# A change to a kernel

A Trainium2 kernel in raw Bass. Each change is traced through the code before it is run; then its result is given, and at the end why.

## The inputs

From the reference program:

~~~python
kernel_name = 'mk_seq_postln_d1_jaxref_r8_ee2948'
_drawn_inputs = setup_inputs
def setup_inputs(seed: int=0):
    np.random.seed(seed)
    _w = jnp.asarray
    def _L0_attn_setup():
        import jax, jax.numpy as jnp
        import numpy as np
        D_MODEL = 128
        N_HEADS = 16
        SEQ_LEN = 256
        BATCH = 4
        D_HEAD = D_MODEL // N_HEADS
        key = jax.random.key(seed)
        ks = jax.random.split(key, 5)
        s = 1.0 / np.sqrt(D_MODEL)
        x = jax.random.normal(ks[0], (BATCH, SEQ_LEN, D_MODEL), dtype=jnp.float32)
        W_qkv = jax.random.uniform(ks[1], (3 * D_MODEL, D_MODEL), jnp.float32, -s, s)
        b_qkv = jax.random.uniform(ks[2], (3 * D_MODEL,), jnp.float32, -s, s)
        W_o = jax.random.uniform(ks[3], (D_MODEL, D_MODEL), jnp.float32, -s, s)
        b_o = jax.random.uniform(ks[4], (D_MODEL,), jnp.float32, -s, s)
        return {'x': x, 'W_qkv': W_qkv, 'b_qkv': b_qkv, 'W_o': W_o, 'b_o': b_o}
    _L0_attn_in = _L0_attn_setup()
    def _L0_ffn_setup():
        import jax, jax.numpy as jnp
        import numpy as np
        B, T, D = (2, 256, 128)
        DCD = 512
        RET = 128
        NEXP = 512
        NKEYS = 64
        H = 4
        KPH = 8
        key = jax.random.key(seed)
        ks = jax.random.split(key, 10)
        s = lambda k, shape, scale: jax.random.normal(k, shape, jnp.float32) * scale
        return {'hidden_states': jax.random.normal(ks[0], (B, T, D), jnp.float32), 'Wg': s(ks[1], (D, DCD), 0.02), 'bg': jnp.zeros((DCD,), jnp.float32), 'Wu': s(ks[2], (D, DCD), 0.02), 'bu': jnp.zeros((DCD,), jnp.float32), 'Wd': s(ks[3], (DCD, D), 0.02), 'bd': jnp.zeros((D,), jnp.float32), 'Wq': s(ks[4], (D, RET * H), 0.02), 'keys': s(ks[5], (H, NKEYS, 2, RET // 2), 0.02), 'down_embed': s(ks[6], (NEXP, D), 0.02), 'up_embed': s(ks[7], (NEXP, D), 0.02)}
    _L0_ffn_in = _L0_ffn_setup()
    _d = {'L0_attn_x': _L0_attn_in['x'], 'L0_attn_W_qkv': _L0_attn_in['W_qkv'], 'L0_attn_b_qkv': _L0_attn_in['b_qkv'], 'L0_attn_W_o': _L0_attn_in['W_o'], 'L0_attn_b_o': _L0_attn_in['b_o'], 'L0_ffn_Wg': _L0_ffn_in['Wg'], 'L0_ffn_bg': _L0_ffn_in['bg'], 'L0_ffn_Wu': _L0_ffn_in['Wu'], 'L0_ffn_bu': _L0_ffn_in['bu'], 'L0_ffn_Wd': _L0_ffn_in['Wd'], 'L0_ffn_bd': _L0_ffn_in['bd'], 'L0_ffn_Wq': _L0_ffn_in['Wq'], 'L0_ffn_keys': _L0_ffn_in['keys'], 'L0_ffn_down_embed': _L0_ffn_in['down_embed'], 'L0_ffn_up_embed': _L0_ffn_in['up_embed']}
    _x0 = _d['L0_attn_x']
    _d['L0_attn_x'] = jax.random.normal(jax.random.fold_in(jax.random.key(seed), 1), (4, 1024, 128), dtype=_x0.dtype)
    del _x0
    return _d
def setup_inputs(seed=0):
    import zlib
    import numpy as np
    out = dict(_drawn_inputs(seed))
    spreads = {'L0_ffn_bg': (0.0, 0.8), 'L0_ffn_bu': (0.0, 0.8), 'L0_ffn_bd': (0.0, 0.1)}
    factors = {'L0_ffn_Wg': 4.416,
     'L0_ffn_Wu': 4.35,
     'L0_ffn_Wd': 3.949,
     'L0_ffn_Wq': 8.0,
     'L0_ffn_keys': 8.0,
     'L0_ffn_down_embed': 7.049,
     'L0_ffn_up_embed': 7.42}
    for name, (base, spread) in spreads.items():
        noise = np.random.default_rng([zlib.crc32(name.encode()), seed]).standard_normal(out[name].shape)
        drawn = base * np.exp(spread * noise) if base else spread * noise
        out[name] = jnp.asarray(drawn.astype(out[name].dtype))
    for name, factor in factors.items():
        out[name] = (out[name] * factor).astype(out[name].dtype)
    return out
~~~

## The kernel

This version passes the check below. Parts that the changes do not touch are left out, as marked.

~~~python
from contextlib import ExitStack
import concourse.bass as bass
from concourse import mybir
F32 = mybir.dt.float32
BF16 = mybir.dt.bfloat16
U32 = mybir.dt.uint32
ALU = mybir.AluOpType
ACT = mybir.ActivationFunctionType
AX = mybir.AxisListType
P = 128
BATCH, SEQ, D = 4, 1024, 128
HEADS, DH = 16, 8
TOKENS = BATCH * SEQ
TILES = TOKENS // P
CHUNK = 512
CHUNKS = TOKENS // CHUNK
TPC = CHUNK // P
HG = 4
GH = HEADS // HG
GROUPS = BATCH * HG
PARTS = 3
SPLIT_ROWS = PARTS * PARTS * DH
M_ROW = SPLIT_ROWS
VW = DH + 1
# ... lines 25 to 32 left out
SM_SCALE = float(DH) ** -0.5
# ... lines 34 to 37 left out
for _half, _tiles in ((0, (0, 1)), (0, (2, 3)), (1, (0, 1)), (1, (2, 3)), (1, (4, 5)), (1, (6, 7))):
    _at, _off = [], 0
    for _j in _tiles:
        _q0 = max(P * _j, CHUNK * _half)
        _w = CHUNK * (_half + 1) - _q0
# ... lines 43 to 49 left out
DIAG_UNITS = [k for k, (h, at, w) in enumerate(UNITS) if at[0][0] >= 4 * h]
SPG = NU * GH
MPG = len(DIAG_UNITS) * GH
MAXC = []
for _i in range(SEQ // P - 1, -1, -1):
    _end = P * (_i + 1)
    for _part, (_c0, _c1) in enumerate([(0, CHUNK), (CHUNK, _end)] if _end > CHUNK else [(0, _end)]):
        for _hh in range(GH):
            MAXC.append((_i, _part, _hh, _c0, _c1))
CPG = len(MAXC)
AHEAD = 20
GROUP_ORDER = "psxxxpxxsxxsxsxpxspxxsxxpxxxspxxssxxsxpxsxxxsxpxxxsxspsxxsxpxxsxsxxsxpxxsxpxsxsxsxsx"
CARRIED = 4
# ... lines 63 to 68 stand in the diff
M_STEPS = 6
NCAND = 2 * KPH + 2 * (KPH - 2)
PE_ORDER = ("out3-1 hid1+1 sim3+1 sum+2 mix0 exp0+1 hid2+1 hid3+1 exp1+1 exp2+1 mix1 out0 out1 mix2 exp3+1 "
             "turn+2 mix3 sim0+2 out2 sim1+2 hid0+2 sim2+2").split()
ACT_ORDER = ("g0+1 cs2+1 sq-1 g1+1 e4 sp+2 e5 cs3+1 d0+1 g2+1 g3+1 d1+1 x0+1 e6 l0+1 e7 d2+1 d3+1 xt+2 e0+1 "
# ... lines 74 to 78 left out
def step_of(word):
    name = word.rstrip("+-0123456789")
    rest = word[len(name):]
    at = next((i for i, ch in enumerate(rest) if ch in "+-"), len(rest))
    return name, int(rest[:at]) if at else None, int(rest[at:]) if at < len(rest) else 0
# ... lines 84 to 101 left out
def by_dve(n):
    return sum(item[0] == "up" for item in RING_ITEMS[:n + 1])
def wait_alone(eng, signal, value, done):
    if not isinstance(value, int):
        value = eng.to_reg(value)
# ... lines 107 to 113 stand in the diff
    r_scr = nc.dram_tensor("r_scr", [BATCH, P, P], F32).ap()
    with ExitStack() as ctx:
        def sb(name, shape, dt=F32):
            return ctx.enter_context(nc.sbuf_tensor(name, shape, dt))
        def sem(name):
            return ctx.enter_context(nc.semaphore(name))
        ps = ctx.enter_context(nc.psum_tensor("ps", [P, 8, 512], F32))
# ... lines 121 to 133 left out
        bo_col = sb("bo_col", [P, 1])
# ... lines 135 to 137 left out
        x_loaded = [sem(f"x_loaded{u}") for u in range(2)]
# ... lines 139 to 145 left out
        xT_ready = sem("xT_ready")
        xT_read = sem("xT_read")
        qk_ready = sem("qk_ready")
        v_ready = sem("v_ready")
        q_read = sem("q_read")
        v_read = sem("v_read")
# ... lines 152 to 159 stand in the diff
        mrow_loaded = [sem(f"mrow_loaded{u}") for u in range(2)]
        mx_ready = sem("mx_ready")
        mx_read = sem("mx_read")
        m_chain = sem("m_chain")
        m_stored = sem("m_stored")
        v_staged = sem("v_staged")
        s_ready = sem("s_ready")
# ... lines 167 to 169 left out
        o_read = sem("o_read")
        o_stored = [sem(f"o_stored{h}") for h in range(2)]
        xb_made = sem("xb_made")
# ... lines 173 to 210 left out
        x_chunks = x.rearrange("b (h t p) d -> (b h) p t d", h=SEQ // CHUNK, p=P)
        out_chunks = out.rearrange("b (h t p) d -> (b h) p t d", h=SEQ // CHUNK, p=P)
        xbT = sb("xbT", [P, CHUNKS, CHUNK])
        dn = sb("dn", [P, BATCH, P])
        attO = sb("attO", [P, 2, CHUNK])
        rcpB = sb("rcpB", [P, 2, CHUNK])
        Os = sb("Os", [P, 2, CHUNK])
        def load_dens(eng, b):
            for g in range(HG):
                src = o_scr[b * HG + g].rearrange("(h r) t -> h r t", r=32)[:, DH, :].rearrange("h (k t) -> h k t", t=P)
                eng.dma_start(dn[32 * g:32 * g + 32, b, :], src).then_inc(dn_loaded, 16)
        def load_att(eng, c):
            b, u = divmod(c, 2)
            rows = o_scr[b * HG:(b + 1) * HG].rearrange("g (h r) t -> (g h) r t", r=32)
            eng.dma_start(attO[:, u, :], rows[:, 0:DH, CHUNK * u:CHUNK * (u + 1)]).then_inc(att_loaded[u], 16)
            each = r_scr[b].rearrange("(h k) t -> h (k t)", k=SEQ // P)[:, CHUNK * u:CHUNK * (u + 1)]
# ... lines 227 to 233 stand in the diff
            return q_scr[bass.ds(b * HG, HG), :, s, :, CHUNK * u:CHUNK * (u + 1)].rearrange("n h d t -> (n h) d t")
        def k_part(b, u, s):
            return k_scr[bass.ds(b * HG, HG), :, s, :, CHUNK * u:CHUNK * (u + 1)].rearrange("n h d t -> (n h) d t")
# ... lines 237 to 254 stand in the diff
            wqkv_nat = sa("wqkv_nat", [P, 3, P])
            wo_nat = sa("wo_nat", [P, P])
            down_nat = sa("down_nat", [P, FC, D])
            wq_nat = sa("wq_nat", [P, F])
# ... lines 259 to 261 left out
            xin = sa("xin", [P, 2, TPC, D])
            xT = sa("xT", [P, 2, CHUNK])
            qf = sa("qf", [P, 2, 2, CHUNK])
            rf = sa("rf", [P, 2, 2, CHUNK])
# ... lines 266 to 272 stand in the diff
                    sp.dma_start(wo_nat[:], W_o).then_inc(prep_loaded, 16)
                    sp.wait_ge(kbd_zeroed, 1)
                    for p in range(2):
                        for h in range(RH):
# ... lines 277 to 281 left out
                    sp.dma_start(Wd_sb[:], Wd.rearrange("(c p) d -> p c d", p=P)).then_inc(wts_loaded, 16)
                    sp.dma_start(up_sb[:], up.rearrange("(c p) d -> p c d", p=P)).then_inc(wts_loaded, 16)
                    for i, bias in enumerate((bg, bu)):
                        sp.dma_start(bgu[:, i, :], bias.rearrange("(c p) -> p c", p=P),
# ... lines 286 to 295 stand in the diff
                    sp.wait_ge(wts_loaded, 16 * 7)
                @block.gpsimd
                def _(pool):
                    pool.memset(ident[:], 0.0).then_inc(consts_made, 1)
                    pool.wait_ge(consts_made, 1)
                    pool.affine_select(out=ident[:], in_=ident[:], compare_op=ALU.not_equal, fill=1.0, base=0,
                                       pattern=[[1, P]], channel_multiplier=-1).then_inc(consts_made, 1)
                    pool.memset(kbdT[:], 0.0).then_inc(kbd_zeroed, 1)
                    pool.memset(vaug[:], 1.0).then_inc(consts_made, 1)
                    pool.memset(mhalf[:], -0.5)
# ... lines 306 to 328 stand in the diff
                    bqkv = b_qkv.rearrange("(w p) -> p w", w=3)
                    act.dma_start(bqk[:], bqkv[:, 0:2], allow_slow_non_contiguous=True).then_inc(wqkv_loaded, 16)
                    act.dma_start(bo_col[:], b_o.rearrange("(p o) -> p o", o=1),
                                  allow_slow_non_contiguous=True).then_inc(wqkv_loaded, 16)
                    act.dma_start(bv_row[:], b_qkv.rearrange("(w d) -> w d", w=3)[2:3, :].broadcast_to([P, D])).then_inc(wqkv_loaded, 16)
                    for u in range(2):
                        act.dma_start(xin[:, u, :, :], x_chunks[u]).then_inc(x_loaded[u], 16)
                    def turned_weights(n, bank, dst):
                        act.wait_ge(wT_ready, n)
                        src = ps[:, bank, 0:dst.free_size()]
                        if len(dst.shape) == 3:
                            src = src.rearrange("p (a b) -> p a b", b=P)
                        act.activation(dst, src, ACT.Copy).then_inc(wT_read, 1)
# ... lines 342 to 367 stand in the diff
                @block.tensor
                def _(pe):
                    pe.wait_ge(consts_made, 2)
                    pe.wait_ge(wqkv_loaded, 64)
                    for w in range(3):
                        mm = pe.transpose(ps[:, 0, P * w:P * (w + 1)], wqkv_nat[:, w, :], ident[:])
                    mm.then_inc(wT_ready, 1)
                    pe.wait_ge(wT_read, 1)
                    def turn(b, u):
                        n = 2 * b + u
                        pe.wait_ge(x_loaded[u], 16 * b + 16)
                        pe.wait_ge(xT_read, n + 1)
                        for t in range(TPC):
                            mm = pe.transpose(ps[:, u, P * t:P * (t + 1)], xin[:, u, t, :], ident[:])
                        mm.then_inc(xT_ready, 1)
                    def project(b, u):
                        n = 2 * b + u
                        pe.wait_ge(xT_read, n + 1 + FREE)
                        for w in range(2):
                            pe.wait_ge(q_read, 2 * n + w + 1)
                            pe.matmul(ps[:, 2 + 2 * w + u, :], WqkvT[:, w, :], xT[:, u, :],
                                      start=True, stop=True).then_inc(qk_ready, 1)
                        pe.wait_ge(v_read, n + 1)
                        for t in range(TPC):
                            mm = pe.matmul(ps[:, 6 + u, P * t:P * (t + 1)], xT[:, u, P * t:P * (t + 1)],
# ... lines 393 to 399 stand in the diff
                        project(b, 1)
                    turn(BATCH - 1, 1)
                    project(BATCH - 1, 0)
                    project(BATCH - 1, 1)
                    pe.wait_ge(xT_read, 2 * BATCH + FREE)
                    pe.wait_ge(q_read, 4 * BATCH + 2 * FREE)
                    pe.wait_ge(prep_loaded, 16 * 11)
                    pe.wait_ge(consts_made, 4)
                    pe.matmul(ps[:, 1, 0:P], wo_nat[:], center[:], start=True, stop=True).then_inc(wT_ready, 1)
                    for bank, blocks in ((2, [down_nat[:, c, :] for c in range(4)]),
                                         (3, [wq_nat[:, P * c:P * (c + 1)] for c in range(4)]),
                                         (4, [kbdT[:, c, :] for c in range(4)])):
                        for c in range(4):
                            mm = pe.transpose(ps[:, bank, P * c:P * (c + 1)], blocks[c], ident[:])
                        mm.then_inc(wT_ready, 1)
                    pe.wait_ge(wT_read, 5)
                    for c in range(4):
                        mm = pe.matmul(ps[:, 5, P * c:P * (c + 1)], WqT[:, c, :], kbd[:, c, :], start=True, stop=True)
                    mm.then_inc(wT_ready, 1)
                @block.vector
                def _(dve):
                    dve.sem_inc(xT_read, FREE)
                    dve.sem_inc(v_read, FREE)
                    dve.memset(Qx[:], 0.0).then_inc(pads_made, 1)
                    dve.wait_ge(consts_made, 3)
                    dve.wait_ge(wqkv_loaded, 64)
# ... lines 426 to 454 stand in the diff
                    split(BATCH - 1, 0)
                    split(BATCH - 1, 1)
        with ExitStack() as phase:
            def sa(name, shape, dt=F32):
                return phase.enter_context(nc.sbuf_tensor(name, shape, dt))
            probs = sa("probs", [P, 2, GH, 2 * CHUNK])
            Vg = sa("Vg", [P, 2, SEQ // P, GH, VW])
            tri = sa("tri", [P, CHUNK])
            junk = sa("junk", [P, 4, CHUNK], BF16)
            mx = sa("mx", [P, GH, SEQ // P, 2])
            mm_ = sa("rowmax", [P, 32])
            mr = sa("mr", [P, 32])
            msp = sa("msp", [P, PARTS * 32], BF16)
            mT = sa("mT", [P, PARTS * 32], BF16)
            with nc.Block() as block:
                @block.sync
                def _(sp):
                    def m_rows(g, u, reg):
# ... lines 473 to 475 left out
                        src = m_scr[reg].rearrange("n (b c) (s r) -> b (n s) c r", b=4, s=PARTS)
                        for blk in range(4):
                            dst = Qa[M_ROW:M_ROW + PARTS, u, :, :].rearrange(
                                "s h (i b r) -> s b (h i) r", b=4, r=32)[:, blk]
                            sp.dma_start(dst, src[blk]).then_inc(mrow_loaded[u], 16)
# ... lines 481 to 494 stand in the diff
                        sp.dma_start(o_scr[bass.ds(n, 1), :, CHUNK * half:CHUNK * (half + 1)].rearrange(
                            "n p t -> (n p) t"), Os[:, half, :]).then_inc(o_stored[half], 16)
                    def load_next_max(n, u):
                        sp.wait_ge(mx_read, CPG * (n - 1))
                        load_parts(sp, Qx[:, u], Kx[:, u], bass.ds(n, 1), xop_loaded[u])
                    def group(n, u, ahead):
                        sp.wait_ge(s_ready, SPG * n + ONE)
                        load_parts(sp, Qa[:, 1 - u], Ka[:, 1 - u], bass.ds(n + 1, 1), sop_loaded[1 - u])
# ... lines 503 to 505 left out
                        m_rows(n + 1, 1 - u, bass.ds(n + 1, 1))
                        store_o(n, 1)
                    load_next_max(2, 0)
                    with sp.Fori(0, GROUPS // 2 - 2) as i:
                        for u in range(2):
                            group(2 * i + u, u, True)
                    group(GROUPS - 4, 0, True)
                    group(GROUPS - 3, 1, False)
                    group(GROUPS - 2, 0, False)
                    for half in range(2):
                        sp.wait_ge(o_stored[half], 16 * HG * (BATCH - 1) + ONE)
                    for b in range(BATCH - 1):
                        load_dens(sp, b)
                    store_o(GROUPS - 1, 0)
                    sp.wait_ge(rcp_made, 1)
                    sp.dma_start(r_scr[0:BATCH - 1].rearrange("b p t -> p b t"),
                                 dn[:, 0:BATCH - 1, :]).then_inc(rcp_stored, 16)
# ... lines 523 to 525 left out
                    store_o(GROUPS - 1, 1)
                @block.gpsimd
                def _(pool):
                    pool.memset(tri[:], 0.0).then_inc(consts_made, 1)
                    pool.wait_ge(consts_made, 5)
                    pool.affine_select(out=tri[:, CHUNK - P:CHUNK], in_=tri[:, CHUNK - P:CHUNK], compare_op=ALU.is_ge,
# ... lines 532 to 534 left out
                    def group(n):
                        for r, k in enumerate(DIAG_UNITS):
                            step = UNITS[k][1][1][3]
                            for hh in range(GH):
                                wait_alone(pool, exp_done, SPG * n + GH * k + hh + 1 + FREE, pads_made)
# ... lines 540 to 542 left out
                    with pool.Fori(0, GROUPS) as n:
                        group(n)
                @block.scalar
                def _(act):
                    act.sem_inc(exp_done, FREE)
                    def copy_out(n, half):
                        act.wait_ge(pv_done, PPG * n + (HALF_PIECES if half == 0 else PPG) + PV_START)
                        act.wait_ge(o_stored[half], 16 * n + ONE)
                        act.activation(Os[:, half, :], ps[:, O_BANK, :], ACT.Copy).then_inc(o_read, 1)
                    def group(n):
                        for e in range(SPG):
                            k, hh = divmod(e, GH)
# ... lines 555 to 557 left out
                            if e == COPY_AT[1] and not isinstance(n, int):
# ... lines 559 to 561 left out
                            act.wait_ge(s_ready, SPG * n + e + 1 + ONE)
                            bank = S_BANK + 2 * (e % 2)
                            act.activation(probs[:, k % 2, hh, 0:width],
                                           ps[:, bank:bank + 2, :].rearrange("p a c -> p (a c)")[:, 0:width],
                                           ACT.Exp, scale=SM_SCALE).then_inc(exp_done, 1)
                    group(0)
                    with act.Fori(1, GROUPS) as n:
                        group(n)
                    copy_out(GROUPS - 1, 1)
                @block.tensor
                def _(pe):
                    pe.sem_inc(pv_done, PV_START)
                    def max_chunk(base, f, u, load):
                        i, part, hh, c0, c1 = MAXC[f]
                        if f == 0:
                            pe.wait_ge(xop_loaded[u], load)
                        if not (isinstance(base, int) and base + f < X_SLOTS):
                            pe.wait_ge(mx_read, base + f + 1 - X_SLOTS)
                        pe.matmul(ps[:, X_BANK + f % X_SLOTS, 0:c1 - c0], Qx[:, u, hh, P * i:P * (i + 1)],
                                  Kx[:, u, hh, c0:c1], start=True, stop=True).then_inc(mx_ready, 1)
                    def products(n, u, r):
                        k, place = PIECES[r]
                        half, tiles, width = UNITS[k]
                        if r == 0:
                            pe.wait_ge(o_read, 2 * n + ONE)
                            pe.wait_ge(v_staged, n + 3)
                        if r == HALF_PIECES:
                            pe.wait_ge(o_read, 2 * n + 1 + ONE)
                        if place == 0 and k in DIAG_UNITS:
                            pe.wait_ge(masked, MPG * n + GH * (DIAG_UNITS.index(k) + 1))
                        elif place == 0:
                            pe.wait_ge(exp_done, SPG * n + GH * (k + 1) + FREE)
                        j, q0, w, off = tiles[place]
                        for hh in range(GH):
                            mm = pe.matmul(ps[32 * hh:32 * hh + VW, O_BANK, q0 - CHUNK * half:q0 - CHUNK * half + w],
                                           Vg[:, u, j, hh, :], probs[:, k % 2, hh, off:off + w],
                                           start=(j == 0), stop=(j == 4 * half + 3), skip_group_check=True)
                        mm.then_inc(pv_done, 1)
# ... lines 600 to 606 stand in the diff
                            bank = S_BANK + 2 * (e % 2) + off // CHUNK
                            mm = pe.matmul(ps[:, bank, off % CHUNK:off % CHUNK + w], Ka[:, u, hh, P * j:P * (j + 1)],
# ... lines 609 to 617 stand in the diff
                            if step == "s":
                                scores(n, u, e, turn + 1)
                                e += 1
                            elif step == "p":
                                if r >= CARRIED:
                                    products(n, u, r - CARRIED)
                                elif not isinstance(n, int) or n > 0:
                                    products(n - 1, 1 - u, PPG - CARRIED + r)
                                r += 1
                            else:
# ... lines 628 to 634 stand in the diff
                    with pe.Fori(0, GROUPS // 2 - 2) as i:
                        for u in range(2):
                            group(2 * i + 2 + u, u, i + 1, 0)
                    group(GROUPS - 2, 0, GROUPS // 2 - 1, 1)
                    group(GROUPS - 1, 1, GROUPS // 2 - 1, 2)
                    for r in range(PPG - CARRIED, PPG):
                        products(GROUPS - 1, 1, r)
                @block.vector
                def _(dve):
                    dve.memset(ps[:, O_BANK, :], 0.0).then_inc(v_staged, 1)
                    dve.memset(mx[:], -BIG).then_inc(v_staged, 1)
                    dve.tensor_copy(Vg[:, 0, :, :, :], vaug[:, 0, :, :, :]).then_inc(v_staged, 1)
                    dve.wait_ge(v_staged, 3)
                    dve.wait_ge(pads_made, 3)
                    def max_chunk(base, f):
                        i, part, hh, c0, c1 = MAXC[f]
                        w = c1 - c0
                        src = ps[:, X_BANK + f % X_SLOTS, 0:w]
                        if c1 == P * (i + 1):
                            wait_alone(dve, mx_ready, base + f + 1, pads_made)
                        else:
                            dve.wait_ge(mx_ready, base + f + 1)
                        if c1 == P * (i + 1):
                            dve.tensor_tensor_reduce(out=junk[:, f % 4, 0:w], in0=src, in1=tri[:, CHUNK - w:CHUNK], scale=1.0,
                                                     scalar=-BIG, op0=ALU.add, op1=ALU.max,
                                                     accum_out=mx[:, hh, i, 1:2]).then_inc(mx_read, 1)
                        else:
                            dve.tensor_reduce(mx[:, hh, i, 0:1], src, AX.X, ALU.max).then_inc(mx_read, 1)
                    def split_max(g):
                        c = M_STEPS * g
                        dve.wait_ge(mx_read, CPG * (g + 1))
                        dve.tensor_tensor(mm_[:].rearrange("p (h i) -> p h i", h=GH), mx[:, :, :, 0], mx[:, :, :, 1],
# ... lines 667 to 679 left out
                    for f in range(CPG):
                        max_chunk(0, f)
                    split_max(0)
                    for f in range(AHEAD):
                        max_chunk(CPG, f)
                    def group(n, u, last):
                        for f in range(CPG):
                            if f == 12 and last < 2:
                                dve.wait_ge(pv_done, PPG * n + PV_START)
                                dve.tensor_copy(Vg[:, 1 - u, :, :, :], vaug[:, bass.ds(n + 1, 1), :, :, :].rearrange(
                                    "p n j h d -> p (n j) h d")).then_inc(v_staged, 1)
                            if f + AHEAD < CPG and last < 2:
                                max_chunk(CPG * (n + 1), f + AHEAD)
                            elif f + AHEAD >= CPG and last < 1:
                                max_chunk(CPG * (n + 2), f + AHEAD - CPG)
                            if f + AHEAD == CPG - 1 and last < 2:
                                split_max(n + 1)
                    with dve.Fori(0, GROUPS // 2 - 1) as i:
                        for u in range(2):
                            group(2 * i + u, u, 0)
                    group(GROUPS - 2, 0, 1)
                    group(GROUPS - 1, 1, 2)
# ... lines 702 to 708 left out
                    dve.wait_ge(dn_loaded, 16 * HG * (BATCH - 1))
                    dve.reciprocal(dn[:, 0:BATCH - 1, :], dn[:, 0:BATCH - 1, :]).then_inc(rcp_made, 1)
        operands.close()
        with ExitStack() as phase:
            def sa(name, shape, dt=F32):
                return phase.enter_context(nc.sbuf_tensor(name, shape, dt))
            attnT = sa("attnT", [P, 2, CHUNK])
# ... lines 716 to 721 left out
            x1T = sa("x1T", [P, 2, CHUNK])
            x1bT = sa("x1bT", [P, 3, CHUNK])
# ... lines 724 to 734 left out
            gate = sa("gate", [P, FC, CHUNK])
            h = sa("h", [P, 2, FC, CHUNK])
            sG = sa("sG", [P, 2, FC, CHUNK])
# ... lines 738 to 740 left out
            TURN, RING_BANK, AT, OUT, E_BANK = 0, 1, 4, 5, 6
            LAST = CHUNKS - 1
            def ring(item):
                return ps[:, RING_BANK + RING_AT[item] % RING, :]
            def tiles(t):
                return slice(P * t, P * (t + 1))
            with nc.Block() as block:
                @block.sync
                def _(sp):
                    for half in range(2):
                        sp.wait_ge(o_stored[half], 16 * GROUPS + ONE)
                    load_dens(sp, BATCH - 1)
                    sp.wait_ge(rcp_made, 2)
                    sp.dma_start(r_scr[BATCH - 1], dn[:, BATCH - 1, :]).then_inc(rcp_stored, 16)
# ... lines 755 to 767 left out
                def _(pool):
# ... lines 769 to 794 left out
                    def below_first(c, p):
                        these = slice(PRH * p, PRH * (p + 1))
# ... lines 797 to 814 left out
                def _(act):
                    act.activation(eps_col[:], mhalf[:, 0:1], ACT.Copy, bias=EPS, scale=0.0).then_inc(consts_made, 1)
                    def spread(c, bank, which, made, done, var):
                        act.wait_ge(made, c + 1 if which == 0 else TPC * (c + 1))
                        for t in range(TPC):
                            if t >= 2 or c > 0:
                                act.wait_ge(done, TPC * c + t - 1)
                            act.activation(squares[:, t % 2, :], ps[:, bank, tiles(t)], ACT.Square, scale=float(D) ** -0.5,
                                           accum_out=ss[:, which, c % 2, t:t + 1]).then_inc(done, 1)
                        act.wait_ge(done, TPC * (c + 1))
                        act.activation(veps[:, which, c % 2, :], ss[:, which, c % 2, :], ACT.Identity,
                                       bias=eps_col[:, 0:1]).then_inc(var, 1)
# ... lines 827 to 830 left out
                    def x1_turned(c):
# ... lines 832 to 836 left out
                        act.activation(x1T[:, c % 2, :], ps[:, TURN, :], ACT.Copy).then_inc(x1T_copied, 1)
                        act.activation(x1bT[:, c % 3, :], ps[:, TURN, :], ACT.Identity,
                                       bias=bd_col[:, 0:1]).then_inc(x1T_copied, 1)
# ... lines 840 to 845 left out
                    def exps(c, g):
# ... lines 847 to 849 left out
                        for hd in range(g % 2 * 2, g % 2 * 2 + 2):
# ... lines 851 to 854 left out
                            act.activation(ps[:, E_BANK + k % 2, :], S[:, t, hd, :], ACT.Exp,
                                           bias=nb[:, c % 2, j:j + 1]).then_inc(e_ready, 1)
                    def exps8(c, p):
                        these = slice(PRH * p, PRH * (p + 1))
                        act.wait_ge(d8_ready, 2 * c + p + 1)
                        act.activation(D8[:, these, :], D8[:, these, :], ACT.Exp).then_inc(et_ready, 1)
                    def logs(c, p):
                        these = slice(PRH * p, PRH * (p + 1))
                        act.wait_ge(den_ready, 2 * c + p + 1)
                        act.activation(lnd[:, these], den[:, these], ACT.Ln).then_inc(ln_ready, 1)
                    def gates(c, f):
# ... lines 866 to 868 left out
                        act.activation(gate[:, f, :], ring(("gate", c, f)), ACT.Silu,
                                       bias=bgu[:, 0, f:f + 1]).then_inc(ring_act, 1)
# ... lines 871 to 885 left out
                def _(pe):
# ... lines 887 to 892 left out
                    def first_sum(c):
                        pe.wait_ge(attnT_ready, c + 1)
                        if c == 0:
                            pe.wait_ge(xb_made, CHUNKS)
                        if c > 0:
                            pe.wait_ge(x1T_copied, 2 * c)
                        for t in range(TPC):
                            pe.matmul(ps[:, TURN, tiles(t)], attnT[:, c % 2, tiles(t)], WoC[:], start=True, stop=False)
                            mm = pe.matmul(ps[:, TURN, tiles(t)], xbT[:, c, tiles(t)], center[:], start=False, stop=True)
                        mm.then_inc(y_ready, 1)
                    def x1_turn(c):
                        pe.wait_ge(x1_ready, c + 1)
                        for t in range(TPC):
                            mm = pe.transpose(ps[:, TURN, tiles(t)], x1[:, t, :], ident[:])
# ... lines 907 to 923 left out
                    def combine(c, t):
# ... lines 925 to 929 left out
                        for e in range(FC):
                            mm = pe.transpose(ps[:, AT, tiles(e)], A[:, t, 0, tiles(e)], ident[:])
                        mm.then_inc(at_ready, 1)
                    def output(c, t):
# ... lines 934 to 938 left out
                        dst = ps[:, OUT, tiles(t)]
                        pe.matmul(dst, x1bT[:, c % 3, tiles(t)], center[:], start=True, stop=False)
                        for f in range(FC):
                            pe.matmul(dst, h[:, c % 2, f, tiles(t)], Wd_sb[:, f, :], start=False, stop=False)
                        for e in range(FC):
                            mm = pe.matmul(dst, Wt[:, t, e, :], up_sb[:, e, :], start=False, stop=(e == FC - 1))
                        mm.then_inc(out_ready, 1)
                    pe.wait_ge(wsum_made, 4)
                    steps = {"sim": sims, "mix": combine, "out": output, "hid": hidden, "exp": experts, "sum": first_sum,
                             "turn": x1_turn}
# ... lines 949 to 951 left out
                def _(dve):
                    def normalise(c):
# ... lines 954 to 956 left out
                        if c == 1:
                            dve.wait_ge(dn_loaded, 16 * HG * BATCH)
                            dve.reciprocal(dn[:, BATCH - 1, :], dn[:, BATCH - 1, :]).then_inc(rcp_made, 1)
                        dve.tensor_tensor(x1[:], ps[:, TURN, :].rearrange("p (t d) -> p t d", t=TPC),
                                          rstd[:, 0, c % 2, :].unsqueeze(2).broadcast_to([P, TPC, D]),
                                          ALU.mult).then_inc(x1_ready, 1)
                    def finish(c):
# ... lines 964 to 966 left out
                        dve.tensor_tensor(fin[:, c % 2], ps[:, OUT, :].rearrange("p (t d) -> p t d", t=TPC),
# ... lines 968 to 974 left out
                    def candidates(c, p):
                        these = slice(PRH * p, PRH * (p + 1))
# ... lines 977 to 989 left out
                    def dens(c, p):
                        these = slice(PRH * p, PRH * (p + 1))
                        dve.wait_ge(et_ready, 2 * c + p + 1)
                        dve.tensor_reduce(den[:, these], D8[:, these, :], AX.X, ALU.add).then_inc(den_ready, 1)
                    def shifts(c, p):
                        these = slice(PRH * p, PRH * (p + 1))
# ... lines 996 to 998 left out
                    def masks(c, g):
# ... lines 1000 to 1003 left out
                        for hd in range(g % 2 * 2, g % 2 * 2 + 2):
                            k = TPC * RH * c + RH * t + hd
                            j = RH * t + hd
                            bank = ps[:, E_BANK + k % 2, 0:NEXP - 1]
# ... lines 1008 to 1016 left out
                    def weights(c, t):
# ... lines 1018 to 1022 left out
                        dve.tensor_tensor(Wt[:, t], ps[:, AT, :].rearrange("p (e t) -> p e t", e=FC),
# ... lines 1024 to 1041 left out
def kernel(**inputs):
# ... lines 1043 to 1048 left out
    for name in _INS:
        a = _np.ascontiguousarray(inputs[name])
        arrays[f"in_{name}_dram"] = a
        args.append(nc.dram_tensor(f"in_{name}_dram", a.shape, _mybir.dt.from_np(a.dtype), kind="ExternalInput").ap())
    for i, (shape, dtype) in enumerate(_OUTS):
        dt = _mybir.dt.from_np(_np.dtype(dtype))
        args.append(nc.dram_tensor(f"out_{i}_dram", shape, dt, kind="ExternalOutput").ap())
# ... lines 1056 to 1059 left out
~~~

## The check

Each version is built for the chip and then run in the instruction-level simulator with its race detector on. The run must end, and the outputs must be finite and agree with the reference within bounds. A version can fail by a data race, a semaphore race, a deadlock, NaN or inf, wrong values, a read of memory that it has not written, or a refusal by the build. The simulator fills memory that was never written with NaN and refuses most reads of bytes that still belong to an earlier tile.

## Change 1, to the kernel above

~~~diff
--- before.py
+++ after.py
@@ -63,6 +63,8 @@
 COPY_AT = (12, 4)
 X_SLOTS = 3
 FREE = 2
+QS = 4
+LOADS = 8
 ONE = 1
 S_BANK, O_BANK, X_BANK = 0, 4, 5
 PV_START = 4
@@ -107,7 +109,7 @@
     eng.wait_ge(done, 1)
     eng.wait_ge(signal, value)
 def build(nc, x, W_qkv, b_qkv, W_o, b_o, Wg, bg, Wu, bu, Wd, bd, Wq, keys, down, up, out):
-    q_scr = nc.dram_tensor("q_scr", [GROUPS, GH, 5, DH, SEQ], BF16).ap()
+    q_scr = nc.dram_tensor("q_scr", [GROUPS, GH, PARTS, DH, SEQ], BF16).ap()
     k_scr = nc.dram_tensor("k_scr", [GROUPS, GH, PARTS, DH, SEQ], BF16).ap()
     m_scr = nc.dram_tensor("m_scr", [GROUPS, P, PARTS * 32], BF16).ap()
     o_scr = nc.dram_tensor("o_scr", [GROUPS, P, SEQ], F32).ap()
@@ -152,8 +154,8 @@
         r_made = sem("r_made")
         p2_made = sem("p2_made")
         p3_made = sem("p3_made")
-        qk_stored = [sem(f"qk_stored{u}") for u in range(2)]
-        p3_stored = [sem(f"p3_stored{u}") for u in range(2)]
+        qk_stored = [sem(f"qk_stored{u}") for u in range(QS)]
+        p3_stored = [sem(f"p3_stored{u}") for u in range(QS)]
         pads_made = sem("pads_made")
         xop_loaded = [sem(f"xop_loaded{u}") for u in range(2)]
         sop_loaded = [sem(f"sop_loaded{u}") for u in range(2)]
@@ -227,7 +229,7 @@
             eng.dma_start(rcpB[:, u, :], each.unsqueeze(1).broadcast_to([HEADS, DH, CHUNK])).then_inc(att_loaded[u], 16)
         operands = ctx.enter_context(ExitStack())
         vaug = operands.enter_context(nc.sbuf_tensor("vaug", [P, GROUPS, SEQ // P, GH, VW], F32))
-        qs = operands.enter_context(nc.sbuf_tensor("qs", [P, 2, 2, PARTS, CHUNK], BF16))
+        qs = operands.enter_context(nc.sbuf_tensor("qs", [P, QS, 2, PARTS, CHUNK], BF16))
         Qx, Kx, Qa, Ka = [operands.enter_context(nc.sbuf_tensor(name, [P, 2, GH, SEQ], BF16))
                           for name in ("Qx", "Kx", "Qa", "Ka")]
         def q_part(b, u, s):
@@ -237,18 +239,22 @@
         def load_parts(eng, qdst, kdst, g, done):
             rows = PARTS * DH
             for r in range(PARTS):
-                src = q_scr[g, :, r:r + PARTS, :, :].rearrange("n h s d t -> (n s d) h t")
-                eng.dma_start(qdst[rows * r:rows * (r + 1), :, :], src).then_inc(done, 16)
+                for at, parts in ((0, slice(r, PARTS)), (PARTS - r, slice(0, r))):
+                    if parts.stop > parts.start:
+                        n = DH * (parts.stop - parts.start)
+                        eng.dma_start(qdst[rows * r + DH * at:rows * r + DH * at + n, :, :], q_scr[g, :, parts, :, :].rearrange(
+                            "n h s d t -> (n s d) h t")).then_inc(done, 16)
                 eng.dma_start(kdst[rows * r:rows * (r + 1), :, :],
                               k_scr[g].rearrange("n h s d t -> (n s d) h t")).then_inc(done, 16)
-        STORES = 6
+        STORES = 4
         def store_parts(sp, b):
             for u in range(2):
                 sp.wait_ge(p2_made, 4 * b + 2 * u + 2)
-                for s in (0, 1, 3, 4):
-                    sp.dma_start(q_part(b, u, s), qs[:, u, 0, s % PARTS, :]).then_inc(qk_stored[u], 16)
                 for s in (0, 1):
-                    sp.dma_start(k_part(b, u, s), qs[:, u, 1, s, :]).then_inc(qk_stored[u], 16)
+                    sp.dma_start(q_part(b, u, s), qs[:, (2 * b + u) % QS, 0, s, :]).then_inc(
+                        qk_stored[(2 * b + u) % QS], 16)
+                    sp.dma_start(k_part(b, u, s), qs[:, (2 * b + u) % QS, 1, s, :]).then_inc(
+                        qk_stored[(2 * b + u) % QS], 16)
         with ExitStack() as phase:
             def sa(name, shape, dt=F32):
                 return phase.enter_context(nc.sbuf_tensor(name, shape, dt))
@@ -266,7 +272,7 @@
             with nc.Block() as block:
                 @block.sync
                 def _(sp):
-                    for signal in (*qk_stored, v_ready, p3_made, s_ready, *o_stored, o_read):
+                    for signal in (s_ready, *o_stored, o_read):
                         sp.sem_inc(signal, ONE)
                     sp.dma_start(down_nat[:], down.rearrange("(c p) d -> p c d", p=P)).then_inc(prep_loaded, 16)
                     sp.dma_start(wq_nat[:], Wq).then_inc(prep_loaded, 16)
@@ -286,10 +292,10 @@
                                      allow_slow_non_contiguous=True).then_inc(wts_loaded, 16)
                     sp.dma_start(bd_col[:], bd.rearrange("(p o) -> p o", o=1),
                                  allow_slow_non_contiguous=True).then_inc(wts_loaded, 16)
-                    with sp.Fori(0, BATCH - 1) as b:
+                    for b in range(BATCH - 1):
                         store_parts(sp, b)
                     for u in range(2):
-                        sp.wait_ge(qk_stored[u], STORES * 16 + ONE)
+                        sp.wait_ge(qk_stored[u], STORES * 16)
                         sp.wait_ge(p3_stored[u], 32)
                     sp.wait_ge(pads_made, 2)
                     load_parts(sp, Qx[:, 0], Kx[:, 0], bass.ds(0, 1), xop_loaded[0])
@@ -306,23 +312,21 @@
                     pool.wait_ge(consts_made, 2)
                     pool.tensor_scalar(center[:], ident[:], -1.0 / D, None, ALU.add).then_inc(consts_made, 1)
                     pool.memset(Kx[:], 0.0).then_inc(pads_made, 1)
-                    def third_parts(b, store=True):
+                    for b in range(BATCH):
                         for u in range(2):
-                            if not isinstance(b, int) or b > 0:
-                                pool.wait_ge(p3_stored[u], 32 * b)
+                            n = 2 * b + u
+                            if b > 1:
+                                pool.wait_ge(p3_stored[n % QS], 32)
                             for w in range(2):
-                                pool.wait_ge(p2_made, 4 * b + 2 * u + w + 1)
-                                pool.tensor_tensor(qs[:, u, w, 2, :], rf[:, u, w, :], qs[:, u, w, 1, :],
+                                pool.wait_ge(p2_made, 2 * n + w + 1)
+                                pool.tensor_tensor(qs[:, n % QS, w, 2, :], rf[:, u, w, :], qs[:, n % QS, w, 1, :],
                                                    ALU.subtract).then_inc(p3_made, 1)
-                            if not store:
-                                continue
-                            pool.wait_ge(p3_made, 4 * b + 2 * u + 2 + ONE)
-                            pool.dma_start(q_part(b, u, 2), qs[:, u, 0, 2, :]).then_inc(p3_stored[u], 16)
-                            pool.dma_start(k_part(b, u, 2), qs[:, u, 1, 2, :]).then_inc(p3_stored[u], 16)
-                    third_parts(0)
-                    with pool.Fori(1, BATCH - 1) as b:
-                        third_parts(b)
-                    third_parts(BATCH - 1, store=False)
+                            if b < BATCH - 1:
+                                pool.wait_ge(p3_made, 2 * n + 2)
+                                pool.dma_start(q_part(b, u, 2), qs[:, n % QS, 0, 2, :]).then_inc(
+                                    p3_stored[n % QS], 16)
+                                pool.dma_start(k_part(b, u, 2), qs[:, n % QS, 1, 2, :]).then_inc(
+                                    p3_stored[n % QS], 16)
                 @block.scalar
                 def _(act):
                     act.dma_start(wqkv_nat[:], W_qkv.rearrange("(c p) d -> p c d", p=P)).then_inc(wqkv_loaded, 16)
@@ -342,26 +346,24 @@
                     turned_weights(1, 0, WqkvT[:, :, :])
                     act.wait_ge(wqkv_loaded, 64)
                     act.sem_inc(q_read, 2 * FREE)
-                    def first_parts(b, more):
+                    for b in range(BATCH):
                         for u in range(2):
-                            if more:
-                                act.wait_ge(xT_ready, 2 * b + u + 1)
-                                act.dma_start(xin[:, u, :, :], x_chunks[bass.ds(2 * b + u + 2, 1)].rearrange(
-                                    "c p t d -> (c p) t d")).then_inc(x_loaded[u], 16)
-                            act.wait_ge(xT_read, 2 * b + u + 1 + FREE)
-                            act.activation(xbT[:, 2 * b + u, :] if isinstance(b, int) else
-                                           xbT[:, bass.ds(2 * b + u, 1), :].rearrange("p c t -> p (c t)"),
-                                           xT[:, u, :], ACT.Identity, bias=bo_col[:, 0:1]).then_inc(xb_made, 1)
-                            act.wait_ge(qk_stored[u], STORES * 16 * b + ONE)
+                            n = 2 * b + u
+                            if b < BATCH - 1:
+                                act.wait_ge(xT_ready, n + 1)
+                                act.dma_start(xin[:, u, :, :], x_chunks[n + 2]).then_inc(x_loaded[u], 16)
+                            act.wait_ge(xT_read, n + 1 + FREE)
+                            act.activation(xbT[:, n, :], xT[:, u, :], ACT.Identity, bias=bo_col[:, 0:1]).then_inc(xb_made, 1)
+                            if b > 1:
+                                act.wait_ge(qk_stored[n % QS], STORES * 16)
                             for w in range(2):
-                                act.wait_ge(qk_ready, 4 * b + 2 * u + w + 1)
+                                act.wait_ge(qk_ready, 2 * n + w + 1)
+                                if b > 0:
+                                    act.wait_ge(r_made, 2 * (n - 2) + w + 1)
                                 act.activation(qf[:, u, w, :], ps[:, 2 + 2 * w + u, :], ACT.Identity,
                                                bias=bqk[:, w:w + 1])
-                                act.activation(qs[:, u, w, 0, :], ps[:, 2 + 2 * w + u, :], ACT.Identity,
+                                act.activation(qs[:, n % QS, w, 0, :], ps[:, 2 + 2 * w + u, :], ACT.Identity,
                                                bias=bqk[:, w:w + 1]).then_inc(q_read, 1)
-                    with act.Fori(0, BATCH - 1) as b:
-                        first_parts(b, True)
-                    first_parts(BATCH - 1, False)
                     for n, (bank, dst) in enumerate(((1, WoC[:, :]), (2, downT[:, :]), (3, WqT[:, :, :]),
                                                      (4, kbd[:, :, :]), (5, Wsim[:, :, :]))):
                         turned_weights(n + 2, bank, dst)
@@ -393,7 +395,7 @@
                                            WqkvT[:, 2, :], start=True, stop=True)
                         mm.then_inc(v_ready, 1)
                     turn(0, 0)
-                    with pe.Fori(0, BATCH - 1) as b:
+                    for b in range(BATCH - 1):
                         turn(b, 1)
                         project(b, 0)
                         turn(b + 1, 0)
@@ -426,29 +428,30 @@
                     def copy_turned(b, u):
                         n = 2 * b + u
                         dve.wait_ge(xT_ready, n + 1)
-                        if not isinstance(b, int) or b > 0:
-                            dve.wait_ge(v_ready, n - 1 + ONE)
+                        if b > 0:
+                            dve.wait_ge(v_ready, n - 1)
                             dve.wait_ge(xb_made, n - 1)
                         dve.tensor_copy(xT[:, u, :], ps[:, u, :]).then_inc(xT_read, 1)
                     def split(b, u):
                         n = 2 * b + u
                         for w in range(2):
                             dve.wait_ge(q_read, 2 * n + w + 1 + 2 * FREE)
-                            dve.wait_ge(p3_made, 4 * b + ONE)
-                            dve.tensor_tensor(rf[:, u, w, :], qf[:, u, w, :], qs[:, u, w, 0, :],
+                            if b > 0:
+                                dve.wait_ge(p3_made, 2 * (n - 2) + w + 1)
+                            dve.tensor_tensor(rf[:, u, w, :], qf[:, u, w, :], qs[:, n % QS, w, 0, :],
                                               ALU.subtract).then_inc(r_made, 1)
                             dve.wait_ge(r_made, 2 * n + w + 1)
-                            dve.tensor_copy(qs[:, u, w, 1, :], rf[:, u, w, :]).then_inc(p2_made, 1)
-                        dve.wait_ge(v_ready, n + 1 + ONE)
+                            dve.tensor_copy(qs[:, n % QS, w, 1, :], rf[:, u, w, :]).then_inc(p2_made, 1)
+                        dve.wait_ge(v_ready, n + 1)
                         for t in range(TPC):
-                            dst = vaug[:, bass.ds(b * HG, HG), TPC * u + t, :, 0:DH]
+                            dst = vaug[:, b * HG:(b + 1) * HG, TPC * u + t, :, 0:DH]
                             last = dve.tensor_tensor(dst, ps[:, 6 + u, P * t:P * (t + 1)].rearrange(
                                 "p (g h d) -> p g h d", g=HG, d=DH), bv_row[:].rearrange(
                                 "p (g h d) -> p g h d", g=HG, d=DH), ALU.add)
                         last.then_inc(v_read, 1)
                     copy_turned(0, 0)
                     copy_turned(0, 1)
-                    with dve.Fori(0, BATCH - 1) as b:
+                    for b in range(BATCH - 1):
                         for u in range(2):
                             split(b, u)
                             copy_turned(b + 1, u)
@@ -481,14 +484,18 @@
                     load_parts(sp, Qx[:, 1], Kx[:, 1], bass.ds(1, 1), xop_loaded[1])
                     store_parts(sp, BATCH - 1)
                     for u in range(2):
-                        sp.wait_ge(p3_made, 4 * (BATCH - 1) + 2 * u + 2 + ONE)
-                        sp.dma_start(q_part(BATCH - 1, u, 2), qs[:, u, 0, 2, :]).then_inc(qk_stored[u], 16)
-                        sp.dma_start(k_part(BATCH - 1, u, 2), qs[:, u, 1, 2, :]).then_inc(qk_stored[u], 16)
+                        sp.wait_ge(p3_made, 4 * (BATCH - 1) + 2 * u + 2)
+                        sp.dma_start(q_part(BATCH - 1, u, 2), qs[:, (2 * BATCH - 2 + u) % QS, 0, 2, :]).then_inc(
+                            qk_stored[(2 * BATCH - 2 + u) % QS], 16)
+                        sp.dma_start(k_part(BATCH - 1, u, 2), qs[:, (2 * BATCH - 2 + u) % QS, 1, 2, :]).then_inc(
+                            qk_stored[(2 * BATCH - 2 + u) % QS], 16)
                     sp.wait_ge(pads_made, 5)
                     load_parts(sp, Qa[:, 0], Ka[:, 0], bass.ds(0, 1), sop_loaded[0])
                     for u in range(2):
-                        sp.wait_ge(qk_stored[u], STORES * 16 * BATCH + 32 + ONE)
-                        sp.wait_ge(p3_stored[u], 32 * (BATCH - 1))
+                        for slot, stores in ((u, 2 * STORES), (u + 2, 2 * STORES + 2)):
+                            sp.wait_ge(qk_stored[slot], 16 * stores)
+                        sp.wait_ge(p3_stored[u], 64)
+                        sp.wait_ge(p3_stored[u + 2], 32)
                     m_rows(0, 0, bass.ds(0, 1))
                     def store_o(n, half):
                         sp.wait_ge(o_read, 2 * n + half + 1 + ONE)
@@ -600,7 +607,7 @@
                     def scores(n, u, e, load):
                         k, hh = divmod(e, GH)
                         if e == 0:
-                            pe.wait_ge(sop_loaded[u], 6 * 16 * load)
+                            pe.wait_ge(sop_loaded[u], LOADS * 16 * load)
                             pe.wait_ge(mrow_loaded[u], 4 * 16 * load)
                         pe.wait_ge(exp_done, SPG * n + e + 1)
                         for j, q0, w, off in UNITS[k][1]:
@@ -609,9 +616,9 @@
                                            Qa[:, u, hh, q0:q0 + w], start=True, stop=True)
                         mm.then_inc(s_ready, 1)
                     for f in range(CPG):
-                        max_chunk(0, f, 0, 6 * 16)
+                        max_chunk(0, f, 0, LOADS * 16)
                     for f in range(AHEAD):
-                        max_chunk(CPG, f, 1, 6 * 16)
+                        max_chunk(CPG, f, 1, LOADS * 16)
                     def group(n, u, turn, last):
                         e = f = r = 0
                         for step in GROUP_ORDER:
@@ -628,7 +635,7 @@
                                 if f + AHEAD < CPG and last < 2:
                                     max_chunk(CPG * (n + 1), f + AHEAD, 1 - u, 0)
                                 elif f + AHEAD >= CPG and last < 1:
-                                    max_chunk(CPG * (n + 2), f + AHEAD - CPG, u, 6 * 16 * (turn + 2))
+                                    max_chunk(CPG * (n + 2), f + AHEAD - CPG, u, LOADS * 16 * (turn + 2))
                                 f += 1
                     group(0, 0, 0, 0)
                     group(1, 1, 0, 0)
~~~

### Trace

1. The hunks in order.
   - Constants `QS = 4` and `LOADS = 8` are added.
   - `q_scr` shrinks from 5 part copies to 3.
   - `qk_stored` and `p3_stored` become four semaphores each.
   - `qs` gets 4 slots.
   - `load_parts` splits the rotated q load in two pieces.
   - `STORES` is 4, and `store_parts` uses slot `(2*b+u) % QS`.
   - The initial `ONE` on `qk_stored`, `v_ready` and `p3_made` goes.
   - The SP, Pool, ScalarE, PE and VectorE loops over `b` are unrolled, with new slots and waits: `r_made` on ScalarE, a per-`w` `p3_made` on VectorE.
   - The phase-2 final stores and waits change.
   - PE load waits use `LOADS`.

2. Does `load_parts` still fill the same rows in the same rotation?
   - r=0: pieces `slice(0,3)` at 0 and `slice(0,0)`, skipped. Rows 0..24 hold parts 0,1,2.
   - r=1: parts 1,2 go to rows 24..40. Part 0 has at=2 and goes to 24+16=40..48.
   - r=2: part 2 goes to 48..56. Parts 0,1 have at=1 and go to 56..72.
   - The old slices `r:r+PARTS` over copies 0,1,2,0,1 gave 012, 120, 201, which is the same. The destination takes its partitions from dim 0. In the source, s and d have strides 8192 and 1024 elements with d of size 8, so they merge, and n has size 1.

3. DMAs per `load_parts`: q gives 1+2+2=5 and k gives 3, so 8. `LOADS * 16` = 128 is the full count. The PE waits use 128 for slot 0 and slot 1, then `LOADS * 16 * (turn + 2)`, and in `scores` `LOADS * 16 * load`. Each waits for a complete total. The call with load 0 has f + AHEAD at least 20, so `if f == 0` never fires. No printed wait keeps 6*16.

4. Slot contents of `qs`, with n = 2b+u: slot 0 holds n=0,4; slot 1 holds 1,5; slot 2 holds 2,6; slot 3 holds 3,7. `store_parts` issues q and k for s=0,1, so 4 DMAs (64) per n. Its wait on `p2_made` is 4b+2u+2 = 2n+2, which is both w of that n. Part 0 was written by ScalarE before `q_read`, which VectorE awaited before the increment of `p2_made`. The reads are ordered.

5. Can ScalarE overwrite part 0 while it is still read?
   - At n=4 it waits `qk_stored[0]` at 64, the four stores of n=0. The stores of n=4 need `p2_made` 10, which follows this write, so nothing else can fill the count.
   - n=5, 6, 7 do the same with slots 1, 2, 3.
   - VectorE's read at n-4 lies below the `r_made` wait.
   - n=0..3 are first uses.

6. `qf[:, u, w]` has only two slots, and the old `qk_stored` wait used to protect it. At n=2, w=0 the new wait is `r_made` 1, the subtract of n=0, w=0. At n=7, w=1 it is 2*5+2 = 12, the subtract of n=5, w=1. VectorE increments in order 2n+w+1, so the replacement guards the exact reader.

7. `rf` and part 1 on VectorE.
   - At n=2, w=0: `p3_made` 1, Pool's read of n=0, w=0. At n=7, w=1: 12, the read of n=5, w=1. Pool increments per w in the same order, and all previous `rf` readers are covered.
   - `rf`'s copy reader is VectorE itself, and Pool's subtract waited on its `p2_made`, so it is complete as well.
   - Part 1 of slot n%4 was read by Pool at n-4, older still, and by store DMAs, covered through `q_read` behind ScalarE's wait.
   - VectorE's read of its own `rf` keeps the `r_made` wait, as the Trainium skill's VectorE page on the drain demands.

8. Part 2 on Pool. For b=2,3 it waits `p3_stored[n % QS]` at 32: slots 0,1 from n=0,1 and slots 2,3 from n=2,3, two DMAs each. The stores go out after `p3_made` 2n+2, both subtracts. For b=3 Pool skips the DMA. `p3_stored[0]` reaches 64 only after Pool passed its 32 wait, so counts from two rounds do not mix.

9. Phase-1 end on SP waits `qk_stored[u]` at 64 while the round of n=4+u has also been issued. Can the later DMAs meet that wait? The skill's DMA page warns that two DMAs in flight on one semaphore can. Here SP issued n=4's stores after `p2_made` 10, which needs ScalarE at n=4, which waited for 64 first. For slot 1 the value is 12, behind n=5. The first round has therefore landed. `p3_stored[u]` 32 is gated likewise. Groups 0 and 1 come from b=0, so their DRAM bytes are complete, and b=1,2 stores hit other groups.

10. Phase-2 totals.
    - Slot u: n=u and 4+u give 8 DMAs, and `2 * STORES` = 8 asks 128.
    - Slot u+2: n=2+u and 6+u give 8, plus the two part-2 stores at `(2*BATCH-2+u) % QS` = 2+u, so 10 and 160.
    - `p3_stored[u]` = 64 from n=u and 4+u; `p3_stored[u+2]` = 32 from n=2+u.
    - The SP waits on `p3_made` are 14 and 16, and the total is 16.
    - Groups from 1 batch onward are loaded after these waits in SP's order. All totals are reachable and complete.

11. Removed `ONE`. `v_ready`: `copy_turned` at n waits n-1, so project n-2 has finished with `xT[u]`. `split` waits n+1, its own v product. `s_ready`, `o_stored` and `o_read` keep their increment. The printed `p3_made`, `v_ready` and `qk_stored` waits all lost the `ONE`.

12. Is there a cycle? VectorE runs copy 0, copy 1, split 0, copy 2, split 1, copy 3.
    - ScalarE n=2 needs copy 2 and `r_made` from split 0. Split 0 needs `q_read` 5 and 6 from ScalarE n=0 and `v_ready` 1 from project 0. Copy 2 needs turn 2, after project 0 on PE, with `x_loaded[0]` 32 from the load ScalarE issued at n=0.
    - PE project 2 needs `q_read` 5, which ScalarE gave at n=0.
    - Split 2 needs Pool n=0, which needs `p2_made` from split 0.
    - ScalarE n=4 needs SP's n=0 stores, which need `p2_made` 2 and earlier weight loads only.
    - The last trip, n=7, needs split 5, Pool n=5 and the slot-3 stores of n=3. All point backward.

13. Unrolled indexing. `x_chunks[n + 2]` reaches at most 7 (b=2, u=1), in range of 8, with shape p t d matching `xin[:, u]`. `xbT[:, n, :]` covers 0..7. The `vaug` slice `b*HG:(b+1)*HG` gives four groups, as before. Pool still touches SBUF only.

14. Space. `qs` goes from 12288 to 24576 bytes. Printed in phase 2: `vaug` 18432, four operands 65536, `qs` 24576, `xbT` 16384, `dn` 2048, three others 12288, `probs` 32768, `Vg` 2304, `tri` 2048, `junk` 4096, small ones under 1 KiB; about 181 KB. Against about 208 KiB about 31 KB remain for weights whose declarations are left out; FC-wide fp32 weights are 2048 each, and roughly eight are named. The total cannot be closed, but it does not look over. Four more semaphores are below the 256 on the core, of which some are reserved, in what is printed.

15. No fault was found. The riskiest new accesses are ScalarE's write of `qf` without the old store wait, closed by `act.wait_ge(r_made, 2 * (n - 2) + w + 1)`, and SP's shared-count wait of step 9, closed by ScalarE's `act.wait_ge(qk_stored[n % QS], STORES * 16)`. The remaining doubt is the unseen space total. The forecast is a pass.

Verdict before the run: it passes the check (chance of passing: 90 in 100).

### Result

The version passed the check. It also gave the right result on a Trainium2 chip.

## Why change 1 passed

A near version failed with a semaphore race:

~~~text
SemaphoreRace: Activation (I-248) waits for semaphore $118 qk_stored0 >= 64, which can be met by SP (I-76) (incremented it to 16), SP (I-77) (incremented it to 32), SP (I-78) (incremented it to 48), SP (I-79) (incremented it to 64) and also by SP (I-86) (incremented it to 80), SP (I-87) (incremented it to 96), SP (I-88) (incremented it to 112), SP (I-89) (incremented it to 128): on hardware the wait may pass after either.
~~~

From that version to this one (the hunks that bear on the fault; 3 others are left out):

~~~diff
--- before.py
+++ after.py
@@ -155,6 +155,6 @@
         p2_made = sem("p2_made")
         p3_made = sem("p3_made")
-        qk_stored = [sem(f"qk_stored{u}") for u in range(2)]
-        p3_stored = [sem(f"p3_stored{u}") for u in range(2)]
+        qk_stored = [sem(f"qk_stored{u}") for u in range(QS)]
+        p3_stored = [sem(f"p3_stored{u}") for u in range(QS)]
         pads_made = sem("pads_made")
         xop_loaded = [sem(f"xop_loaded{u}") for u in range(2)]
@@ -252,6 +252,8 @@
                 sp.wait_ge(p2_made, 4 * b + 2 * u + 2)
                 for s in (0, 1):
-                    sp.dma_start(q_part(b, u, s), qs[:, (2 * b + u) % QS, 0, s, :]).then_inc(qk_stored[u], 16)
-                    sp.dma_start(k_part(b, u, s), qs[:, (2 * b + u) % QS, 1, s, :]).then_inc(qk_stored[u], 16)
+                    sp.dma_start(q_part(b, u, s), qs[:, (2 * b + u) % QS, 0, s, :]).then_inc(
+                        qk_stored[(2 * b + u) % QS], 16)
+                    sp.dma_start(k_part(b, u, s), qs[:, (2 * b + u) % QS, 1, s, :]).then_inc(
+                        qk_stored[(2 * b + u) % QS], 16)
         with ExitStack() as phase:
             def sa(name, shape, dt=F32):
@@ -352,5 +356,5 @@
                             act.activation(xbT[:, n, :], xT[:, u, :], ACT.Identity, bias=bo_col[:, 0:1]).then_inc(xb_made, 1)
                             if b > 1:
-                                act.wait_ge(qk_stored[u], STORES * 16 * (b - 1))
+                                act.wait_ge(qk_stored[n % QS], STORES * 16)
                             for w in range(2):
                                 act.wait_ge(qk_ready, 2 * n + w + 1)
~~~

The fragile place is ScalarE's reuse of a `qs` slot at n=4. With four slots, the stores of n=0 and n=2 can both be in flight before ScalarE waits, because nothing makes ScalarE wait on stores until `b > 1`.

The near version put both rounds on `qk_stored[u]` and waited for `STORES * 16 * (b - 1)` = 64. Its message says that I-76 to I-79 meet this wait, and so can I-86 to I-89. These are SP's stores of n=0 and n=2: only `store_parts` raises this semaphore so early, four DMAs a round, and the message counts them to 64 and then to 128. A count of 64 could then mix the two rounds while slot 0 is still being read.

Here `qk_stored[(2 * b + u) % QS]` gives each slot its own semaphore, and ScalarE waits with `act.wait_ge(qk_stored[n % QS], STORES * 16)`. The next increments of slot 0 come from n=4. Those stores need `p2_made` 10, which needs `q_read` from ScalarE after that wait, so only n=0 can supply the 64.

The kernel before the change had two semaphores. It was protected because ScalarE waited there on every `b` before rewriting the slot, so only one round per semaphore was outstanding.

The rule is in the message, and the Trainium skill's DMA page states the hardware side: one semaphore per in-flight slot. The version also gave the right result on the chip.

The trace in hindsight. Steps 5 and 9 decided it: step 5 shows that the stores of n=4 "need `p2_made` 10, which follows this write", and step 9 applies the shared-semaphore warning.

Step 12 is false in one word: the n=0 stores need "`p2_made` 2 and earlier weight loads only". SP also passes `sp.wait_ge(kbd_zeroed, 1)` first. Pool's `kbdT` memset meets it ahead of the Pool loop, so no cycle arises.

Step 14 rested on left-out declarations; the build's acceptance settles that space and semaphores suffice. The counts 128 and 160 in step 10, and 12 in steps 6 and 7, recount correctly.

To carry over. When a change deepens a ring of buffers read by DMAs, check how many rounds can be in flight on each completion semaphore. An intermediate count is sound only if the next round's DMAs on that semaphore cannot be issued before the wait has passed, or before the increments that it counts have all landed.
